# A change to a kernel

A Trainium2 kernel in Tile for eight cores. Each change is traced through the code before it is run; then its result is given, and at the end why.

## The inputs

From the reference program:

~~~python
kernel_name = 'mk_early_fusion_d1_tok_img768_r4_e32d27'
~~~

The reference program's inputs, by name, type and shape, before any split over the cores:

~~~text
x: bfloat16 [16, 3, 96, 96]
txt: bfloat16 [16, 32, 192]
L0_tok_W: bfloat16 [192, 768]
L0_tok_bias: bfloat16 [192]
L0_attn_qkv_w: bfloat16 [576, 192]
L0_attn_qkv_b: bfloat16 [576]
L0_attn_proj_w: bfloat16 [192, 192]
L0_attn_proj_b: bfloat16 [192]
L0_ffn_Wg: bfloat16 [192, 4]
L0_ffn_bg: bfloat16 [4]
L0_ffn_We: bfloat16 [4, 192, 8]
L0_ffn_be: bfloat16 [4, 8]
L0_ffn_W1: bfloat16 [4, 8, 192, 768]
L0_ffn_b1: bfloat16 [4, 8, 768]
L0_ffn_W2: bfloat16 [4, 8, 768, 192]
L0_ffn_b2: bfloat16 [4, 8, 192]
~~~

## The kernel

This version passes the check below.

~~~python
import concourse.bass as bass
from concourse import mybir
from concourse.masks import make_identity
from concourse.kernels.custom_comms.mesh import tile_mesh_allgather_device, tile_mesh_alltoall_device
BF = mybir.dt.bfloat16
F32 = mybir.dt.float32
ACT = mybir.ActivationFunctionType
ALU = mybir.AluOpType
AX = mybir.AxisListType
ALL = ("core_a", "core_b", "hbm")
GRP = [list(range(8))]
N = 68
def input_shard_spec():
    return {
        "x": (ALL, None, None, None),
        "txt": (ALL, None, None),
        "L0_ffn_We": (("core_a", "core_b"), None, None),
        "L0_ffn_be": (("core_a", "core_b"), None),
        "L0_ffn_W1": (("core_a", "core_b"), "hbm", None, None),
        "L0_ffn_b1": (("core_a", "core_b"), "hbm", None),
        "L0_ffn_W2": (("core_a", "core_b"), "hbm", None, None),
        "L0_ffn_b2": (("core_a", "core_b"), "hbm", None),
    }
def kernel(tc, ins, outs):
    nc = tc.nc
    ins = {k: v[tuple(slice(None) for _ in v.shape)] for k, v in ins.items()}
    out = outs[0][:, :, :]
    with tc.tile_pool(name="c", bufs=1) as cp:
        with tc.tile_pool(name="ps", bufs=1, space=bass.MemoryType.PSUM) as pp:
            env = _body(nc, tc, ins, out, cp, pp)
        with tc.tile_pool(name="ps2", bufs=1, space=bass.MemoryType.PSUM) as pp2, \
                tc.collective(replica_groups=GRP, shared_outs=env["shared"], sems=len(env["shared"])) as cc:
            _experts(dict(env, pp2=pp2, cc=cc))
def _body(nc, tc, ins, out, cp, pp):
    turn = [0, 0, None]
    def sm(shape, dt):
        k = turn[2]
        if k is None:
            k = turn[0]
            turn[0] ^= 1
        return pp.tile(shape, dt, name="sm", tag=f"sm{k}", bufs=2)
    def big(shape):
        k = turn[2]
        if k is None:
            k = turn[1]
            turn[1] ^= 1
        return pp.tile(shape, F32, name="big", tag=f"big{k}", bufs=1)
    x_sb = cp.tile([128, 2, 6, 96], BF, name="x_sb")
    tokw = cp.tile([96, 1792], BF, name="tokw")
    txb = cp.tile([96, 192], BF, name="txb")
    qw_in = cp.tile([96, 6, 192], BF, name="qw_in")
    wqkv = cp.tile([97, 2, 36, 32], BF, name="wqkv")
    pw_in = cp.tile([96, 2, 192], BF, name="pw_in")
    pwp = cp.tile([96, 2, 12, 32], BF, name="pwp")
    ident = cp.tile([128, 128], BF, name="ident")
    make_identity(nc, ident[:])
    nc.vector.memset(x_sb[:], 0.0)
    nc.vector.memset(txb[64:96], 0.0)
    nc.vector.memset(tokw[:, 1536:1792], 0.0)
    nc.sync.dma_start(out=tokw[:, 0:1536].rearrange("p (t k) -> p t k", t=2),
                      in_=ins["L0_tok_W"].rearrange("(t p) k -> p t k", p=96))
    for b in range(2):
        for c in range(3):
            for s in range(2):
                eng = nc.gpsimd if c == 2 else (nc.sync, nc.scalar)[s]
                eng.dma_start(out=x_sb[64 * s + 16 * c:64 * s + 16 * c + 16, b, :, 0:96 - 8 * s],
                              in_=ins["x"][b, c].rearrange("(ph pi) w -> pi ph w", pi=16)[:, :, 8 * s:96])
        if b == 0:
            nc.scalar.dma_start(out=txb[0:64], in_=ins["txt"].rearrange("b n c -> (b n) c"))
    nc.vector.memset(wqkv[:], 0.0)
    nc.vector.memset(wqkv[96:97, 1, 12:25, 16:17], 1.0)
    nc.vector.memset(pwp[:], 0.0)
    nc.sync.dma_start(out=qw_in[:], in_=ins["L0_attn_qkv_w"].rearrange("(t p) c -> p t c", p=96))
    with nc.allow_non_contiguous_dma(reason="small biases"):
        nc.scalar.dma_start(out=txb[64:65, :], in_=ins["L0_tok_bias"].unsqueeze(0))
        nc.sync.dma_start(out=wqkv[96:97, 1, :, 0:16], in_=ins["L0_attn_qkv_b"].rearrange("(o h d) -> o h d", o=1, d=16))
        nc.sync.dma_start(out=pw_in[:], in_=ins["L0_attn_proj_w"].rearrange("(t p) c -> p t c", p=96))
        last_dma = nc.sync.dma_start(out=pwp[:, :, 0, 16:17], in_=ins["L0_attn_proj_b"].rearrange("(t p o) -> p t o", p=96, o=1))
    nc.scalar.preload_act_table_set("natural_log_exp_and_others")
    sel = cp.tile([96, 2, N], BF, name="sel")
    nc.gpsimd.memset(sel[:], 0.0)
    for b in range(2):
        nc.gpsimd.affine_select(out=sel[32 * b:32 * b + 32, b], in_=sel[32 * b:32 * b + 32, b], compare_op=ALU.not_equal,
                                fill=1.0, base=36, pattern=[[-1, N]], channel_multiplier=1)
    sela = cp.tile([72, 2, N], BF, name="sela")
    nc.gpsimd.memset(sela[:], 0.0)
    for b in range(2):
        nc.gpsimd.tensor_copy(out=sela[:, b, 0:36], in_=ident[0:72, 36 * b:36 * b + 36])
    selb = cp.tile([96, 72], BF, name="selb")
    nc.vector.memset(selb[:], 0.0)
    nc.vector.memset(selb[64:65], 1.0)
    ones = cp.tile([128, 128], BF, name="ones")
    nc.vector.memset(ones[:], 1.0)
    bones = cp.tile([128, 4, 32], BF, name="bones")
    nc.vector.memset(bones[:], 0.0)
    for j in range(4):
        nc.vector.memset(bones[32 * j:32 * j + 32, j, :], 1.0)
    wpp = cp.tile([128, 3, 12, 32], BF, name="wpp")
    nc.vector.memset(wpp[:], 0.0)
    nident = cp.tile([N, N], BF, name="nident")
    nc.vector.tensor_scalar(out=nident[:], in0=ident[0:N, 0:N], scalar1=-1.0, scalar2=None, op0=ALU.mult)
    mxp, xms = [], []
    for b in range(2):
        t = cp.tile([N, 3, 4, 32], BF, name=f"mxp{b}")
        nc.vector.memset(t[:], 0.0)
        mxp.append(t)
        t = cp.tile([128, 2, N], BF, name=f"xm_{b}")
        xms.append(t)
    xl = cp.tile([128, 2, 2, 4], BF, name="xl")
    w1 = cp.tile([128, 4, 2, 768], BF, name="w1")
    w2 = cp.tile([128, 4, 6, 192], BF, name="w2")
    b1t = cp.tile([128, 4, 6], BF, name="b1t")
    b2t = cp.tile([128, 4, 192], BF, name="b2t")
    wr = cp.tile([128, 2, 13], BF, name="wr")
    nc.gpsimd.memset(wr[0:64, 1], 0.0)
    br = cp.tile([128, 13], BF, name="br")
    Wg, We, bg, be = ins["L0_ffn_Wg"], ins["L0_ffn_We"][0], ins["L0_ffn_bg"], ins["L0_ffn_be"][0]
    with tc.issue_after(last_dma.ins), nc.allow_non_contiguous_dma(reason="small router weights"):
        for e in range(0, 4, 2):
            nc.sync.dma_start(out=w1[:, e:e + 2, 0], in_=ins["L0_ffn_W1"][0, e:e + 2, 0:128].rearrange("e p m -> p e m"))
            for p in (0, 64):
                nc.sync.dma_start(out=w1[p:p + 64, e:e + 2, 1], in_=ins["L0_ffn_W1"][0, e:e + 2, 128:192].rearrange("e p m -> p e m"))
            nc.sync.dma_start(out=w2[:, e:e + 2], in_=ins["L0_ffn_W2"][0, e:e + 2].rearrange("e (p j) d -> p e j d", p=128))
        nc.sync.dma_start(out=b1t[:], in_=ins["L0_ffn_b1"][0].rearrange("e (p j) -> p e j", p=128))
        pid = nc.sync.partition_id()
        half = pid % 2
        other = (pid + 1) % 2
        g_own = pid // 2
        for k, p in ((0, 0), (1, 64)):
            r = slice(128 * k, 128 * k + 128 - p)
            nc.sync.dma_start(out=wr[p:128, k, 0:4], in_=Wg[r])
            nc.sync.dma_start(out=wr[p:128, k, 4:8], in_=We[r, bass.ds(half * 4, 4)])
            nc.sync.dma_start(out=wr[p:128, k, 8:12], in_=We[r, bass.ds(other * 4, 4)])
            nc.sync.dma_start(out=wr[p:128, k, 12:13], in_=Wg[r, bass.ds(g_own, 1)])
        nc.sync.dma_start(out=br[:, 0:4], in_=bg.unsqueeze(0).to_broadcast([128, 4]))
        nc.sync.dma_start(out=br[:, 4:8], in_=be[bass.ds(half * 4, 4)].unsqueeze(0).to_broadcast([128, 4]))
        nc.sync.dma_start(out=br[:, 8:12], in_=be[bass.ds(other * 4, 4)].unsqueeze(0).to_broadcast([128, 4]))
        nc.sync.dma_start(out=br[:, 12:13], in_=bg[bass.ds(g_own, 1)].unsqueeze(0).to_broadcast([128, 1]))
        nc.sync.dma_start(out=b2t[:].rearrange("p e d -> p (e d)"),
                          in_=ins["L0_ffn_b2"][0].rearrange("e d -> (e d)").unsqueeze(0).to_broadcast([128, 768]))
    b1f = cp.tile([128, 4, 6], F32, name="b1f")
    nc.gpsimd.tensor_copy(out=b1f[:], in_=b1t[:])
    identf = cp.tile([128, 72], F32, name="identf")
    nc.gpsimd.tensor_copy(out=identf[:], in_=ident[:, 0:72])
    identl = cp.tile([N, 8], F32, name="identl")
    nc.gpsimd.memset(identl[:], 0.0)
    nc.gpsimd.affine_select(out=identl[:], in_=identl[:], compare_op=ALU.not_equal, fill=1.0, base=-64,
                            pattern=[[-1, 8]], channel_multiplier=1)
    sel8 = cp.tile([8, 72], BF, name="sel8")
    nc.gpsimd.memset(sel8[:], 0.0)
    nc.gpsimd.affine_select(out=sel8[:], in_=sel8[:], compare_op=ALU.not_equal, fill=1.0, base=64,
                            pattern=[[-1, 72]], channel_multiplier=1)
    eps5 = cp.tile([128, 1], F32, name="eps5")
    nc.vector.memset(eps5[:], 1e-5)
    m10 = cp.tile([128, 1], F32, name="m10")
    nc.vector.memset(m10[:], -10.0)
    tiny = cp.tile([128, 1], F32, name="tiny")
    nc.vector.memset(tiny[:], 1e-30)
    nhalf = cp.tile([128, 1], F32, name="nhalf")
    nc.vector.memset(nhalf[:], -0.5)
    wtok = cp.tile([128, 8, 192], BF, name="wtok")
    for hf in range(2):
        ps = sm([128, 4, 192], BF)
        for q in range(4):
            pj = hf * 4 + q
            for t in range(2):
                for s in range(2):
                    o = 768 * t + 8 * s + pj
                    nc.tensor.transpose(out=ps[64 * s:64 * s + 64, q, 96 * t:96 * t + 96],
                                        in_=tokw[:, o:o + 1009:16], identity=ident[0:96, 0:96])
        if hf == 0:
            nc.vector.tensor_copy(out=wtok[:, 0:4], in_=ps[:])
        else:
            nc.scalar.copy(out=wtok[:, 4:8], in_=ps[:])
    for k in range(2):
        ps = sm([96, 6, 96], BF)
        for t in range(6):
            nc.tensor.transpose(out=ps[:, t], in_=qw_in[:, t, 96 * k:96 * k + 96], identity=ident[0:96, 0:96])
        dst = wqkv[0:96, k, :, 0:16]
        src = ps[:].rearrange("p t (h d) -> p (t h) d", d=16)
        if k == 0:
            nc.vector.tensor_copy(out=dst, in_=src)
        else:
            nc.scalar.copy(out=dst, in_=src)
    def proj_prep():
        nc.gpsimd.tensor_copy(out=pwp[:, :, :, 0:16], in_=pw_in[:].rearrange("p t (h d) -> p t h d", d=16))
        ps = sm([128, 3, 2, 96], BF)
        for g in range(3):
            for t in range(2):
                nc.tensor.transpose(out=ps[:, g, t], in_=pwp[:, t, 4 * g:4 * g + 4].rearrange("p h d -> p (h d)"),
                                    identity=ident[0:96, 0:96])
        nc.scalar.copy(out=wpp[:, :, :, 0:16], in_=ps[:].rearrange("p g t (h d) -> p g (t h) d", d=16))
    cnt_u = [0]
    last_exp = [None]
    def ut(shape, dt, name):
        cnt_u[0] += 1
        return cp.tile(shape, dt, name=f"{name}_u{cnt_u[0]}")
    def layernorm(h, n, pool, diag):
        st6 = ut([n, 6], F32, name="st6")
        nc.vector.bn_stats(out=st6[:], in_=h)
        st = ut([n, 2], F32, name="st2")
        nc.vector.bn_aggr(out=st[:], in_=st6[:])
        r = ut([n, 1], F32, name="rs_r")
        t = ut([n, 1], F32, name="rs_t")
        if pool:
            nc.vector.tensor_scalar(out=t[:], in0=st[:, 1:2], scalar1=1e-5, scalar2=None, op0=ALU.add)
            nc.gpsimd.tensor_tensor(out=r[:], in0=t[:], in1=nhalf[0:n], op=ALU.pow)
        else:
            nc.scalar.activation(t[:], st[:, 1:2], ACT.Ln, bias=eps5[0:n])
            nc.scalar.activation(r[:], t[:], ACT.Exp, scale=-0.5)
        hc = ut([n, 192], BF, name="hc")
        if not diag:
            nc.vector.tensor_scalar(out=hc[:], in0=h, scalar1=st[:, 0:1], scalar2=r[:], op0=ALU.subtract, op1=ALU.mult)
            return hc
        nc.vector.tensor_scalar(out=hc[:], in0=h, scalar1=st[:, 0:1], scalar2=None, op0=ALU.subtract)
        dg = ut([n, n], BF, name="dg")
        nc.vector.tensor_scalar(out=dg[:], in0=ident[0:n, 0:n], scalar1=r[:], scalar2=None, op0=ALU.mult)
        return hc, dg
    xT = ut([97, 2, 2, N], BF, name="xT")
    nc.gpsimd.memset(xT[96:97, 1], 1.0)
    def normalised(h, n, lo, hi, pool):
        hc, dg = layernorm(h, n, pool, True)
        ps = sm([96, 2, n], F32)
        for k in range(2):
            nc.tensor.matmul(ps[:, k], hc[:, 96 * k:96 * k + 96], dg[:], start=True, stop=True)
        nc.vector.tensor_copy(out=xT[0:96, :, :, lo:hi], in_=ps[:].rearrange("p k (b n) -> p k b n", b=2))
    turn[2] = 1
    normalised(txb[0:64], 64, 36, 68, True)
    turn[2] = 0
    x_pj = x_sb[:].rearrange("p b ph (pw k) -> p (b ph pw) k", k=16)
    hp = sm([72, 192], F32)
    nc.tensor.matmul(hp[:], selb[:], txb[:], start=True, stop=False)
    for pj in range(8):
        nc.tensor.matmul(hp[:], x_pj[:, :, pj], wtok[:, pj, :], start=False, stop=(pj == 7))
    normalised(hp[:], 72, 0, 36, False)
    h_hi = ut([72, 192], BF, name="h_hi")
    h_lo = ut([72, 192], BF, name="h_lo")
    nc.scalar.copy(out=h_hi[:], in_=hp[:])
    nc.vector.tensor_tensor(out=h_lo[:], in0=hp[:], in1=h_hi[:], op=ALU.subtract)
    qkb = ut([128, 2, 3, 2, N], BF, name="qk")
    for z in range(2):
        turn[2] = z
        ps = sm([128, 3, 2 * N], F32)
        for g in range(3):
            for k in range(2):
                nc.tensor.matmul(ps[:, g], wqkv[0:96 + k, k, 12 * z + 4 * g:12 * z + 4 * g + 4].rearrange("p h d -> p (h d)"),
                                 xT[0:96 + k, k].rearrange("p b n -> p (b n)"), start=(k == 0), stop=(k == 1))
        src = ps[:].rearrange("p g (b n) -> p g b n", b=2)
        if z == 0:
            nc.vector.tensor_copy(out=qkb[:, z], in_=src)
        else:
            nc.scalar.copy(out=qkb[:, z], in_=src)
    h1s = []
    for b in range(2):
        turn[2] = b
        qb, kb = qkb[:, 0, :, b], qkb[:, 1, :, b]
        v_ps = sm([N, 384], F32)
        for k in range(2):
            nc.tensor.matmul(v_ps[:], xT[0:96 + k, k, b], wqkv[0:96 + k, k, 24:36].rearrange("p h d -> p (h d)"),
                             start=(k == 0), stop=(k == 1))
        v = ut([N, 12, 32], BF, name="v")
        nc.scalar.copy(out=v[:].rearrange("p h d -> p (h d)"), in_=v_ps[:])
        def scores(lh, rh, jj, rows=16):
            t = big([128, 2, 512])
            for j2 in range(2):
                j = jj * 2 + j2
                for g in range(3):
                    nc.tensor.matmul(t[0:N, j2, g * N:(g + 1) * N], lh[32 * j:32 * j + rows, g, :],
                                     rh[32 * j:32 * j + rows, g, :], start=True, stop=True)
            return t[0:N, :, 0:3 * N].rearrange("p j (g m) -> p j g m", m=N)
        def attend(E):
            o_ps = sm([128, 2, 3 * N], F32)
            for j in range(4):
                nc.tensor.matmul(o_ps[32 * j:32 * j + 32, 1, :], ones[0:N, 0:32],
                                 E[:, j, :, :].rearrange("p g n -> p (g n)"), start=True, stop=True)
            for j in range(4):
                for g in range(3):
                    h = g * 4 + j
                    nc.tensor.matmul(o_ps[32 * j:32 * j + 32, 0, g * N:(g + 1) * N], v[:, h, :], E[:, j, g, :],
                                     start=True, stop=True)
            lz = ut([128, 3 * N], F32, name="lz")
            nc.scalar.activation(lz[:], o_ps[:, 1], ACT.Ln)
            rz = ut([128, 3 * N], F32, name="rz")
            last_exp[0] = nc.scalar.activation(rz[:], lz[:], ACT.Exp, scale=-1.0)
            o = ut([128, 3, N], BF, name="oT")
            nc.vector.tensor_tensor(out=o[:].rearrange("p g n -> p (g n)"), in0=o_ps[:, 0], in1=rz[:], op=ALU.mult)
            return o
        for jj in range(2):
            S = scores(qb, kb, jj)
            nc.vector.tensor_reduce(out=mxp[b][:, :, 2 * jj:2 * jj + 2, 16].rearrange("p g j -> p j g"), in_=S,
                                    op=ALU.max, axis=AX.X)
        mt = sm([128, 3, N], F32)
        for g in range(3):
            nc.tensor.matmul(mt[:, g], mxp[b][:, g].rearrange("p j d -> p (j d)"), nident[:], start=True, stop=True)
        q2 = ut([128, 3, N], BF, name="q2")
        nc.vector.tensor_tensor(out=q2[:], in0=mt[:], in1=qb, op=ALU.add)
        E1 = ut([N, 4, 3, N], BF, name="E1")
        for jj in range(2):
            ST = scores(kb, q2, jj, 17)
            nc.scalar.activation(E1[:, 2 * jj:2 * jj + 2], ST, ACT.Exp, scale=0.25)
        if b == 0:
            proj_prep()
        oT = attend(E1)
        pj_ps = sm([128, 3, N], F32)
        for go in range(3):
            for g in range(3):
                nc.tensor.matmul(pj_ps[:, go], wpp[:, g, 4 * go:4 * go + 4].rearrange("p h d -> p (h d)"), oT[:, g],
                                 start=(g == 0), stop=(g == 2))
        pjf = pj_ps[:].rearrange("p g n -> p (g n)")
        sq = ut([128, 3 * N], BF, name="sq")
        nc.scalar.activation(sq[:], pjf, ACT.Square)
        ss = sm([128, 3 * N], F32)
        nc.tensor.matmul(ss[:], bones[:].rearrange("p j d -> p (j d)"), sq[:], start=True, stop=True)
        ln2 = ut([128, 3 * N], F32, name="ln2")
        nc.scalar.activation(ln2[:], ss[:], ACT.Ln, bias=tiny[:])
        rn = ut([128, 3 * N], F32, name="rn")
        nc.scalar.activation(rn[:], ln2[:], ACT.Exp, scale=-0.5)
        sT = ut([128, 3, N], BF, name="sT")
        nc.vector.scalar_tensor_tensor(out=sT[:].rearrange("p g n -> p (g n)"), in0=rn[:], scalar=1e12, in1=pjf,
                                       op0=ALU.min, op1=ALU.mult)
        E2 = ut([N, 4, 3, N], BF, name="E2")
        for jj in range(2):
            S2 = scores(sT, sT, jj)
            X2 = ut([N, 2, 3, N], BF, name="X2")
            nc.scalar.activation(X2[:], S2, ACT.Exp, scale=10.0, bias=m10[0:N])
            nc.vector.scalar_tensor_tensor(out=E2[:, 2 * jj:2 * jj + 2].rearrange("p j g n -> p j (g n)"),
                                           in0=S2.rearrange("p j g n -> p j (g n)"), scalar=0.0,
                                           in1=X2[:].rearrange("p j g n -> p j (g n)"), op0=ALU.is_ge, op1=ALU.mult)
        o2T = attend(E2)
        p2 = sm([N, 192], F32)
        nc.tensor.matmul(p2[:], sel[:, b], txb[:], start=True, stop=False)
        nc.tensor.matmul(p2[:], sela[:, b], h_hi[:], start=False, stop=False)
        nc.tensor.matmul(p2[:], sela[:, b], h_lo[:], start=False, stop=False)
        for g in range(3):
            nc.tensor.matmul(p2[:], o2T[:, g], wpp[:, g, :, 0:16], start=False, stop=(g == 2))
        xn = layernorm(p2[:], N, True, False)
        h1 = cp.tile([N, 192], F32, name=f"h1_{b}")
        nc.scalar.copy(out=h1[:], in_=p2[:])
        h1s.append(h1)
        ps = sm([128, 2, N], BF)
        nc.tensor.transpose(out=ps[:, 0], in_=xn[:, 0:128], identity=ident[0:N, 0:N])
        for p in (0, 64):
            nc.tensor.transpose(out=ps[p:p + 64, 1], in_=xn[:, 128:192], identity=ident[0:N, 0:N])
        nc.vector.tensor_copy(out=xms[b][:, 0], in_=ps[:, 0])
        nc.scalar.copy(out=xms[b][:, 1], in_=ps[:, 1])
        nc.gpsimd.tensor_copy(out=xl[:, :, b], in_=xms[b][:, :, 64:68])
    turn[2] = None
    with tc.issue_after(last_exp[0].ins):
        nc.scalar.preload_act_table_set("gelu_and_others")
    Xs = [cp.tile([128, 2, 8, 64], BF, name=f"X_{b}") for b in range(2)]
    XL = cp.tile([128, 2, 8, 8], BF, name="XL")
    rec = [cp.tile([64, 8, 192], BF, name=f"rec{b}") for b in range(2)]
    recl = cp.tile([8, 8, 192], BF, name="recl")
    allo = [cp.tile([64 + 8 * b, 8, 192], BF, name=f"allo{b}") for b in range(2)]
    shared = [t[:] for t in (*Xs, XL, *rec, recl, *allo)]
    return locals()
def _experts(env):
    (nc, tc, cc, Xs, XL, rec, recl, allo, xms, xl, wr, br, w1, w2, b1f, b2t, ident, identf, identl, sel8, h1s, last_exp, pp2,
     ut, cp, out) = (env[k] for k in (
        "nc tc cc Xs XL rec recl allo xms xl wr br w1 w2 b1f b2t ident identf identl sel8 h1s last_exp pp2 "
        "ut cp out").split())
    sems = list(cc.sems)
    def send(dst, src, **pattern):
        s = sems.pop(0)
        inc = cc.remote_dma_broadcast_einops(dst, src, remote_sem=s, **pattern)
        cc.wait_inc(s, inc, acquire=[dst])
    selr = cp.tile([68, 2, 72], F32, name="selr")
    nc.gpsimd.memset(selr[:], 0.0)
    for bb in range(2):
        nc.gpsimd.tensor_copy(out=selr[:, bb, 64 + 4 * bb:68 + 4 * bb], in_=identl[:, 0:4])
    ring = [pp2.tile([128, 512], F32, name=f"bank{i}") for i in range(7)]
    rest = pp2.tile([128, 512], F32, name="rest")
    NT = 4
    hT = cp.tile([128, NT, 6, 576], BF, name="hT")
    acc = ut([128, 9, 192], F32, name="acc")
    snd = ut([128, 9, 192], BF, name="snd")
    nc.gpsimd.memset(acc[0:64, 8], 0.0)
    T0 = [0, 4]
    gate = [ut([128, 4 + b, 4], F32, name="gate") for b in range(2)]
    def logits(b):
        lp = rest[:, 0:13 * (4 + b)].rearrange("p (t c) -> p t c", c=13)
        for i in range(4):
            for k in range(2):
                nc.tensor.matmul(lp[:, i], Xs[b][:, k].rearrange("p r n -> p (r n)")[:, i:512:4], wr[:, k],
                                 start=(k == 0), stop=(k == 1))
        if b == 1:
            for k in range(2):
                nc.tensor.matmul(lp[64:128, 4], XL[:, k].rearrange("p r f -> p (r f)"), wr[:, k], start=(k == 0), stop=(k == 1))
        return lp
    def gates(b):
        t = 4 + b
        lp = logits(b)
        L = ut([128, t, 13], F32, name="L")
        if b == 1:
            nc.gpsimd.memset(L[0:64, 4], 0.0)
        nc.vector.tensor_tensor(out=L[:, 0:4], in0=lp[:, 0:4], in1=br[:].unsqueeze(1).to_broadcast([128, 4, 13]), op=ALU.add)
        if b == 1:
            nc.vector.tensor_tensor(out=L[64:128, 4], in0=lp[64:128, 4], in1=br[64:128], op=ALU.add)
        LE, LG, LO = L[:, :, 4:12], L[:, :, 0:4], L[:, :, 12]
        Z = ut([128, t, 9], F32, name="Z")
        emx = ut([128, t], F32, name="emx")
        nc.vector.tensor_reduce(out=emx[:], in_=LE, op=ALU.max, axis=AX.X)
        nc.vector.tensor_tensor(out=Z[:, :, 0:8], in0=LE, in1=emx[:].unsqueeze(2).to_broadcast([128, t, 8]), op=ALU.subtract)
        yield
        cg = ut([128, t, 4, 4], BF, name="cg")
        nc.vector.tensor_tensor(out=cg[:], in0=LG.unsqueeze(2).to_broadcast([128, t, 4, 4]),
                                in1=LG.unsqueeze(3).to_broadcast([128, t, 4, 4]), op=ALU.is_gt)
        cgc = ut([128, t, 4], F32, name="cgc")
        nc.vector.tensor_reduce(out=cgc[:], in_=cg[:], op=ALU.add, axis=AX.X)
        yield
        top = ut([128, t, 4], F32, name="top")
        nc.vector.scalar_tensor_tensor(out=top[:], in0=cgc[:], scalar=2.0, in1=LG, op0=ALU.is_lt, op1=ALU.mult)
        tsum = ut([128, t], F32, name="tsum")
        nc.vector.tensor_reduce(out=tsum[:], in_=top[:], op=ALU.add, axis=AX.X)
        nc.vector.scalar_tensor_tensor(out=Z[:, :, 8], in0=LO, scalar=2.0, in1=tsum[:], op0=ALU.mult, op1=ALU.subtract)
        yield
        T = ut([128, t, 9], F32, name="T")
        nc.scalar.activation(T[:], Z[:], ACT.Tanh, scale=0.5)
        cmp = ut([128, t, 8, 8], BF, name="cmp")
        nc.vector.tensor_tensor(out=cmp[:], in0=LE.unsqueeze(2).to_broadcast([128, t, 8, 8]),
                                in1=LE.unsqueeze(3).to_broadcast([128, t, 8, 8]), op=ALU.is_gt)
        yield
        cnt = ut([128, t, 8], F32, name="cnt")
        nc.vector.tensor_reduce(out=cnt[:], in_=cmp[:], op=ALU.add, axis=AX.X)
        yield
        og = ut([128, t, 4], F32, name="og")
        nc.vector.tensor_tensor(out=og[:], in0=LG, in1=LO.unsqueeze(2).to_broadcast([128, t, 4]), op=ALU.is_gt)
        ogc = ut([128, t], F32, name="ogc")
        nc.vector.tensor_reduce(out=ogc[:], in_=og[:], op=ALU.add, axis=AX.X)
        yield
        den = ut([128, t, 8], F32, name="den")
        nc.vector.tensor_scalar(out=den[:], in0=T[:, :, 0:8], scalar1=-1.0, scalar2=1.0, op0=ALU.mult, op1=ALU.add)
        rden = ut([128, t, 8], F32, name="rden")
        nc.vector.reciprocal(out=rden[:], in_=den[:])
        yield
        ex = ut([128, t, 8], F32, name="ex")
        nc.vector.scalar_tensor_tensor(out=ex[:], in0=T[:, :, 0:8], scalar=1.0, in1=rden[:], op0=ALU.add, op1=ALU.mult)
        es = ut([128, t, 8], F32, name="es")
        nc.vector.scalar_tensor_tensor(out=es[:], in0=cnt[:], scalar=4.0, in1=ex[:], op0=ALU.is_lt, op1=ALU.mult)
        ssum = ut([128, t], F32, name="ssum")
        nc.vector.tensor_reduce(out=ssum[:], in_=es[:], op=ALU.add, axis=AX.X)
        yield
        gg = ut([128, t], F32, name="gg")
        nc.vector.tensor_scalar(out=gg[:], in0=T[:, :, 8], scalar1=0.5, scalar2=0.5, op0=ALU.mult, op1=ALU.add)
        gg2 = ut([128, t], F32, name="gg2")
        nc.vector.scalar_tensor_tensor(out=gg2[:], in0=gg[:], scalar=1e-6, in1=gg[:], op0=ALU.is_ge, op1=ALU.mult)
        gg3 = ut([128, t], F32, name="gg3")
        nc.vector.scalar_tensor_tensor(out=gg3[:], in0=ogc[:], scalar=2.0, in1=gg2[:], op0=ALU.is_lt, op1=ALU.mult)
        yield
        rsum = ut([128, t], F32, name="rsum")
        nc.vector.reciprocal(out=rsum[:], in_=ssum[:])
        ge = ut([128, t, 4], F32, name="ge")
        nc.vector.tensor_tensor(out=ge[:], in0=es[:, :, 0:4], in1=rsum[:].unsqueeze(2).to_broadcast([128, t, 4]), op=ALU.mult)
        yield
        ge2 = ut([128, t, 4], F32, name="ge2")
        nc.vector.scalar_tensor_tensor(out=ge2[:], in0=ge[:], scalar=1e-6, in1=ge[:], op0=ALU.is_ge, op1=ALU.mult)
        nc.vector.tensor_tensor(out=gate[b][:], in0=ge2[:], in1=gg3[:].unsqueeze(2).to_broadcast([128, t, 4]), op=ALU.mult)
        yield
    lanes = [0, 0]
    events = []
    def put(t, fn):
        events.append((t, len(events), fn))
    SYNC = mybir.DependencyInfo(mybir.DependencyClass.Sync, mybir.DependencyReason.DATA)
    LAG = 600
    units = [0]
    def unit(make):
        bank = ring[units[0] % len(ring)][:]
        units[0] += 1
        parts, done = make(bank)
        fence = []
        t = lanes[0]
        for hf in range(2):
            if hf == 1:
                t = max(lanes[1], t + LAG)
            for i, (cols, lh, rh, o, need) in enumerate(parts[hf]):
                def go(lh=lh, rh=rh, o=o, need=need, st=(hf == 0 and i == 0), lead=(hf == 1 and i == 0),
                       sp=(hf == 1 and i == len(parts[1]) - 1), end=(hf == 0 and i == len(parts[0]) - 1)):
                    assert need is None or need in ready, need
                    m = nc.tensor.matmul(o, lh, rh, start=st, stop=sp)
                    if end:
                        n = nc.sync.nop()
                        tc.add_manual_dep(n.ins, m.ins.name, SYNC, reason="row tiles of one bank")
                        fence.append(n.ins.name)
                    if lead:
                        tc.add_manual_dep(m.ins, fence[0], SYNC, reason="row tiles of one bank")
                put(t, go)
                t += cols
            lanes[hf] = t
        put(t - 1, done)
    def full(fn):
        t = max(lanes)
        put(t, fn)
        lanes[0] = lanes[1] = t + 64
    def aside(fn):
        put(lanes[0], fn)
    ready = set()
    def w_first(r, e, k, j):
        return w1[r, e, k, :].rearrange("p (m j) -> p j m", j=6)[:, j]
    halves = [slice(0, 64), slice(64, 128)]
    def first(s, b, e, j):
        def make(bank):
            parts = [[(512, w_first(r, e, k, j), Xs[b][r, k].rearrange("p r (q i) -> p i (r q)", i=4), bank, None)
                      for k in ((0, 1) if h == j % 2 else (0,))] for h, r in enumerate(halves)]
            def done():
                nc.scalar.activation(hT[:, s % NT, j, 0:512], bank, ACT.Gelu, bias=b1f[:, e, j:j + 1])
                ready.add((s, j))
            return parts, done
        unit(make)
    def first_rest(s, e):
        def make(bank):
            parts = [[(64, w_first(r, e, k, j), XL[r, k].rearrange("p r f -> p (r f)"), bank[:, 64 * j:64 * j + 64], None)
                      for j in range(6) for k in ((0, 1) if h == j % 2 else (0,))] for h, r in enumerate(halves)]
            def done():
                for j in range(6):
                    nc.scalar.activation(hT[:, s % NT, j, 512:576], bank[:, 64 * j:64 * j + 64], ACT.Gelu, bias=b1f[:, e, j:j + 1])
                ready.add((s, 6))
            return parts, done
        unit(make)
    def second(s, b, e, i):
        lo, p0 = (128 * i, 0) if i < 4 else (448, 64)
        t = 4 * b + i
        def make(bank):
            yp = bank[:, 0:192]
            parts = [[(192, hT[r, s % NT, j, lo:lo + 128], w2[r, e, j], yp, (s, 6) if i == 4 and j == 0 else (s, j))
                      for j in range(6)] for r in halves]
            def done():
                def add(dst, src, f):
                    nc.vector.scalar_tensor_tensor(out=dst[p0:, t], in0=src, scalar=gate[b][p0:, i, f:f + 1], in1=acc[p0:, t],
                                                   op0=ALU.mult, op1=ALU.add)
                if e == 0:
                    nc.vector.tensor_scalar(out=acc[p0:, t], in0=yp[p0:], scalar1=gate[b][p0:, i, e:e + 1], scalar2=None, op0=ALU.mult)
                else:
                    add(acc if e < 3 else snd, yp[p0:], e)
                for f in ((0, 1), (2,), (3,), ())[e]:
                    add(acc, b2t[p0:, f], f)
            return parts, done
        unit(make)
    def residual(b):
        rows = 64 + 8 * b
        yo = rest[0:rows, 192:384]
        nc.tensor.matmul(yo, identf[0:64, 0:rows], h1s[b][0:64], start=True, stop=False)
        if b == 1:
            for bb in range(2):
                nc.tensor.matmul(yo, selr[:, bb], h1s[bb][:], start=False, stop=False)
    def give(b):
        send(rec[b][:], snd[:, 4 * b:4 * b + 4], rearrange="R (S a) b c -> S (a b) R c")
    def give_rest():
        send(recl[:], snd[64:128, 8], rearrange="R (S a) c -> S a R c")
    def collect(b):
        rows = 64 + 8 * b
        yo = rest[0:rows, 192:384]
        if b == 1:
            for r in range(8):
                nc.tensor.matmul(yo, sel8[:, 0:rows], recl[:, r], start=False, stop=False)
        for r in range(8):
            nc.tensor.matmul(yo, ident[0:64, 0:rows], rec[b][:, r], start=False, stop=(r == 7))
        fin = ut([rows, 192], BF, name="fin")
        nc.vector.tensor_copy(out=fin[:], in_=yo)
        send(allo[b][:], fin[:], repeat="R p f -> S p R f")
        if b == 1:
            ov = out.rearrange("(r b) n c -> b n r c", b=2)
            nc.sync.dma_start(out=ov[0, 0:64], in_=allo[0][0:64])
            nc.sync.dma_start(out=ov[1, 0:64], in_=allo[1][0:64])
            for bb in range(2):
                nc.scalar.dma_start(out=ov[bb, 64:68], in_=allo[b][64 + 4 * bb:68 + 4 * bb])
    chains = [gates(0), gates(1)]
    def step_chain(b, n=1):
        for _ in range(n):
            next(chains[b], None)
    steps = [(b, e) for b in range(2) for e in range(4)]
    todo = []
    for s, (b, e) in enumerate(steps):
        for j in range(6):
            if (s, j) == (0, 2):
                full(lambda: step_chain(0, 3))
            if (s, j) == (0, 5):
                aside(lambda: step_chain(0, 20))
            if (s, j) == (2, 0):
                full(lambda: step_chain(1))
            if s in (2, 3):
                aside(lambda: step_chain(1))
            first(s, b, e, j)
            if s == 5 and j == 3:
                full(lambda: (residual(0), collect(0)))
            if b == 1 and j == 1:
                first_rest(s, e)
            if s >= 2 and todo and (j or todo[0][0] < s - 1) and not (s == 7 and len(todo) == 1):
                u = todo.pop(0)
                second(*u)
                if u[2:] == (3, 3):
                    put(max(lanes), lambda: give(0))
        todo += [(s, b, e, i) for i in (range(4) if b == 0 else (4, 0, 1, 2, 3))]
    full(lambda: residual(1))
    for n, u in enumerate(todo):
        second(*u)
        if u[2:] == (3, 4):
            put(max(lanes) - 1, give_rest)
    put(max(lanes), lambda: give(1))
    full(lambda: collect(1))
    with tc.manual_schedule(engines={mybir.EngineType.PE, mybir.EngineType.Activation, mybir.EngineType.DVE, mybir.EngineType.SP,
                                     mybir.EngineType.Pool}), \
            tc.issue_after(last_exp[0].ins):
        for b in range(2):
            send(Xs[b][:], xms[b][:, :, 0:64], repeat="R p t n -> S p t R n")
        send(XL[:], xl[:].rearrange("p t b q -> p t (b q)"), repeat="R p t q -> S p t R q")
        for _, _, fn in sorted(events, key=lambda v: v[:2]):
            fn()
~~~

## The check

Each version is built for the chip and then run in the instruction-level simulator with its race detector on. The run must end, and the outputs must be finite and agree with the reference within bounds. A version can fail by a data race, a semaphore race, a deadlock, NaN or inf, wrong values, a read of memory that it has not written, or a refusal by the build. The simulator fills memory that was never written with NaN and refuses most reads of bytes that still belong to an earlier tile. Tile gives a tile its slot at its first write; tiles of one tag take their slots in the order in which the code first writes them, while other ready work may be reordered; a deadlock over slots is found when the kernel is built.

## Change 1, to the kernel above

~~~diff
--- before.py
+++ after.py
@@ -140,16 +140,10 @@
                           in_=ins["L0_ffn_b2"][0].rearrange("e d -> (e d)").unsqueeze(0).to_broadcast([128, 768]))
     b1f = cp.tile([128, 4, 6], F32, name="b1f")
     nc.gpsimd.tensor_copy(out=b1f[:], in_=b1t[:])
-    identf = cp.tile([128, 72], F32, name="identf")
-    nc.gpsimd.tensor_copy(out=identf[:], in_=ident[:, 0:72])
-    identl = cp.tile([N, 8], F32, name="identl")
-    nc.gpsimd.memset(identl[:], 0.0)
-    nc.gpsimd.affine_select(out=identl[:], in_=identl[:], compare_op=ALU.not_equal, fill=1.0, base=-64,
-                            pattern=[[-1, 8]], channel_multiplier=1)
-    sel8 = cp.tile([8, 72], BF, name="sel8")
+    sel8 = cp.tile([64, 128], BF, name="sel8")
     nc.gpsimd.memset(sel8[:], 0.0)
-    nc.gpsimd.affine_select(out=sel8[:], in_=sel8[:], compare_op=ALU.not_equal, fill=1.0, base=64,
-                            pattern=[[-1, 72]], channel_multiplier=1)
+    nc.gpsimd.affine_select(out=sel8[0:8], in_=sel8[0:8], compare_op=ALU.not_equal, fill=1.0, base=64,
+                            pattern=[[-1, 128]], channel_multiplier=1)
     eps5 = cp.tile([128, 1], F32, name="eps5")
     nc.vector.memset(eps5[:], 1e-5)
     m10 = cp.tile([128, 1], F32, name="m10")
@@ -344,36 +338,45 @@
         nc.vector.tensor_copy(out=xms[b][:, 0], in_=ps[:, 0])
         nc.scalar.copy(out=xms[b][:, 1], in_=ps[:, 1])
         nc.gpsimd.tensor_copy(out=xl[:, :, b], in_=xms[b][:, :, 64:68])
+        if b == 1:
+            for lh, n in ((o2T[:, 2], 3), (xms[b][:, 0], 5)):
+                for _ in range(n):
+                    wps = big([128, 2, 512])
+                    nc.tensor.matmul(wps[0:N, 0], lh, w1[:, 0, 0, 0:512], start=True, stop=True)
     turn[2] = None
     with tc.issue_after(last_exp[0].ins):
         nc.scalar.preload_act_table_set("gelu_and_others")
     Xs = [cp.tile([128, 2, 8, 64], BF, name=f"X_{b}") for b in range(2)]
     XL = cp.tile([128, 2, 8, 8], BF, name="XL")
     rec = [cp.tile([64, 8, 192], BF, name=f"rec{b}") for b in range(2)]
-    recl = cp.tile([8, 8, 192], BF, name="recl")
+    recl_t = cp.tile([64, 8, 192], BF, name="recl")
+    nc.gpsimd.memset(recl_t[:], 0.0)
+    recl = recl_t[0:8]
     allo = [cp.tile([64 + 8 * b, 8, 192], BF, name=f"allo{b}") for b in range(2)]
-    shared = [t[:] for t in (*Xs, XL, *rec, recl, *allo)]
+    shared = [t[:] for t in (*Xs, XL, *rec)] + [recl] + [t[:] for t in allo]
     return locals()
 def _experts(env):
-    (nc, tc, cc, Xs, XL, rec, recl, allo, xms, xl, wr, br, w1, w2, b1f, b2t, ident, identf, identl, sel8, h1s, last_exp, pp2,
+    (nc, tc, cc, Xs, XL, rec, recl, recl_t, allo, xms, xl, wr, br, w1, w2, b1f, b2t, ident, sel8, h1s, last_exp, pp2,
      ut, cp, out) = (env[k] for k in (
-        "nc tc cc Xs XL rec recl allo xms xl wr br w1 w2 b1f b2t ident identf identl sel8 h1s last_exp pp2 "
+        "nc tc cc Xs XL rec recl recl_t allo xms xl wr br w1 w2 b1f b2t ident sel8 h1s last_exp pp2 "
         "ut cp out").split())
     sems = list(cc.sems)
     def send(dst, src, **pattern):
         s = sems.pop(0)
         inc = cc.remote_dma_broadcast_einops(dst, src, remote_sem=s, **pattern)
         cc.wait_inc(s, inc, acquire=[dst])
-    selr = cp.tile([68, 2, 72], F32, name="selr")
-    nc.gpsimd.memset(selr[:], 0.0)
-    for bb in range(2):
-        nc.gpsimd.tensor_copy(out=selr[:, bb, 64 + 4 * bb:68 + 4 * bb], in_=identl[:, 0:4])
+    res1 = cp.tile([72, 192], F32, name="res1")
+    nc.gpsimd.tensor_copy(out=res1[0:64], in_=h1s[1][0:64])
+    nc.gpsimd.tensor_copy(out=res1[64:68], in_=h1s[0][64:68])
+    nc.sync.dma_start(out=res1[68:72], in_=h1s[1][64:68])
+    res = [h1s[0][0:64], res1[:]]
     ring = [pp2.tile([128, 512], F32, name=f"bank{i}") for i in range(7)]
     rest = pp2.tile([128, 512], F32, name="rest")
     NT = 4
     hT = cp.tile([128, NT, 6, 576], BF, name="hT")
     acc = ut([128, 9, 192], F32, name="acc")
     snd = ut([128, 9, 192], BF, name="snd")
+    bacc = ut([128, 4, 192], F32, name="bacc")
     nc.gpsimd.memset(acc[0:64, 8], 0.0)
     T0 = [0, 4]
     gate = [ut([128, 4 + b, 4], F32, name="gate") for b in range(2)]
@@ -455,6 +458,11 @@
         ge2 = ut([128, t, 4], F32, name="ge2")
         nc.vector.scalar_tensor_tensor(out=ge2[:], in0=ge[:], scalar=1e-6, in1=ge[:], op0=ALU.is_ge, op1=ALU.mult)
         nc.vector.tensor_tensor(out=gate[b][:], in0=ge2[:], in1=gg3[:].unsqueeze(2).to_broadcast([128, t, 4]), op=ALU.mult)
+        for i in range(4 - 4 * b):
+            pr = ut([128, 4, 192], F32, name="pr")
+            nc.gpsimd.tensor_tensor(out=pr[:], in0=b2t[:], in1=gate[b][:, i].unsqueeze(2).to_broadcast([128, 4, 192]), op=ALU.mult)
+            nc.gpsimd.tensor_tensor(out=pr[:, 0:2], in0=pr[:, 0:2], in1=pr[:, 2:4], op=ALU.add)
+            nc.gpsimd.tensor_tensor(out=bacc[:, i], in0=pr[:, 0], in1=pr[:, 1], op=ALU.add)
         yield
     lanes = [0, 0]
     events = []
@@ -463,18 +471,24 @@
     SYNC = mybir.DependencyInfo(mybir.DependencyClass.Sync, mybir.DependencyReason.DATA)
     LAG = 600
     units = [0]
+    load = [0, 0]
     def unit(make):
         bank = ring[units[0] % len(ring)][:]
         units[0] += 1
         parts, done = make(bank)
+        for hf in range(2):
+            load[hf] += sum(p[0] for p in parts[hf])
         fence = []
         t = lanes[0]
         for hf in range(2):
             if hf == 1:
+                if not parts[1]:
+                    break
                 t = max(lanes[1], t + LAG)
             for i, (cols, lh, rh, o, need) in enumerate(parts[hf]):
                 def go(lh=lh, rh=rh, o=o, need=need, st=(hf == 0 and i == 0), lead=(hf == 1 and i == 0),
-                       sp=(hf == 1 and i == len(parts[1]) - 1), end=(hf == 0 and i == len(parts[0]) - 1)):
+                       sp=(hf == int(len(parts[1]) > 0) and i == len(parts[hf]) - 1),
+                       end=(hf == 0 and len(parts[1]) > 0 and i == len(parts[0]) - 1)):
                     assert need is None or need in ready, need
                     m = nc.tensor.matmul(o, lh, rh, start=st, stop=sp)
                     if end:
@@ -499,8 +513,9 @@
     halves = [slice(0, 64), slice(64, 128)]
     def first(s, b, e, j):
         def make(bank):
+            last = int(load[0] > load[1])
             parts = [[(512, w_first(r, e, k, j), Xs[b][r, k].rearrange("p r (q i) -> p i (r q)", i=4), bank, None)
-                      for k in ((0, 1) if h == j % 2 else (0,))] for h, r in enumerate(halves)]
+                      for k in ((0, 1) if h == last else (0,))] for h, r in enumerate(halves)]
             def done():
                 nc.scalar.activation(hT[:, s % NT, j, 0:512], bank, ACT.Gelu, bias=b1f[:, e, j:j + 1])
                 ready.add((s, j))
@@ -531,49 +546,45 @@
                     nc.vector.tensor_scalar(out=acc[p0:, t], in0=yp[p0:], scalar1=gate[b][p0:, i, e:e + 1], scalar2=None, op0=ALU.mult)
                 else:
                     add(acc if e < 3 else snd, yp[p0:], e)
-                for f in ((0, 1), (2,), (3,), ())[e]:
-                    add(acc, b2t[p0:, f], f)
+                if b == 1:
+                    for f in ((0, 1), (2,), (3,), ())[e]:
+                        add(acc, b2t[p0:, f], f)
+                elif e == 2:
+                    nc.gpsimd.tensor_tensor(out=acc[:, t], in0=acc[:, t], in1=bacc[:, i], op=ALU.add)
             return parts, done
         unit(make)
-    def residual(b):
-        rows = 64 + 8 * b
-        yo = rest[0:rows, 192:384]
-        nc.tensor.matmul(yo, identf[0:64, 0:rows], h1s[b][0:64], start=True, stop=False)
-        if b == 1:
-            for bb in range(2):
-                nc.tensor.matmul(yo, selr[:, bb], h1s[bb][:], start=False, stop=False)
     def give(b):
         send(rec[b][:], snd[:, 4 * b:4 * b + 4], rearrange="R (S a) b c -> S (a b) R c")
     def give_rest():
-        send(recl[:], snd[64:128, 8], rearrange="R (S a) c -> S a R c")
+        send(recl, snd[64:128, 8], rearrange="R (S a) c -> S a R c")
     def collect(b):
-        rows = 64 + 8 * b
-        yo = rest[0:rows, 192:384]
-        if b == 1:
-            for r in range(8):
-                nc.tensor.matmul(yo, sel8[:, 0:rows], recl[:, r], start=False, stop=False)
-        for r in range(8):
-            nc.tensor.matmul(yo, ident[0:64, 0:rows], rec[b][:, r], start=False, stop=(r == 7))
-        fin = ut([rows, 192], BF, name="fin")
-        nc.vector.tensor_copy(out=fin[:], in_=yo)
-        send(allo[b][:], fin[:], repeat="R p f -> S p R f")
-        if b == 1:
-            ov = out.rearrange("(r b) n c -> b n r c", b=2)
-            nc.sync.dma_start(out=ov[0, 0:64], in_=allo[0][0:64])
-            nc.sync.dma_start(out=ov[1, 0:64], in_=allo[1][0:64])
-            for bb in range(2):
-                nc.scalar.dma_start(out=ov[bb, 64:68], in_=allo[b][64 + 4 * bb:68 + 4 * bb])
+        def make(bank):
+            yo = bank[:, 0:192]
+            parts = [[(192, sel8[:], recl_t[:, r], yo, None) for r in range(8) if b == 1], []]
+            parts[0] += [(192, ident[0:64], rec[b][:, r], yo, None) for r in range(8)]
+            def done():
+                rows = 64 + 8 * b
+                fin = ut([rows, 192], BF, name="fin")
+                nc.vector.tensor_tensor(out=fin[:], in0=yo[0:rows], in1=res[b], op=ALU.add)
+                send(allo[b][:], fin[:], repeat="R p f -> S p R f")
+                if b == 1:
+                    ov = out.rearrange("(r b) n c -> b n r c", b=2)
+                    nc.sync.dma_start(out=ov[0, 0:64], in_=allo[0][0:64])
+                    nc.sync.dma_start(out=ov[1, 0:64], in_=allo[1][0:64])
+                    for bb in range(2):
+                        nc.scalar.dma_start(out=ov[bb, 64:68], in_=allo[b][64 + 4 * bb:68 + 4 * bb])
+            return parts, done
+        unit(make)
     chains = [gates(0), gates(1)]
     def step_chain(b, n=1):
         for _ in range(n):
             next(chains[b], None)
     steps = [(b, e) for b in range(2) for e in range(4)]
     todo = []
+    full(lambda: step_chain(0, 3))
     for s, (b, e) in enumerate(steps):
         for j in range(6):
             if (s, j) == (0, 2):
-                full(lambda: step_chain(0, 3))
-            if (s, j) == (0, 5):
                 aside(lambda: step_chain(0, 20))
             if (s, j) == (2, 0):
                 full(lambda: step_chain(1))
@@ -581,22 +592,21 @@
                 aside(lambda: step_chain(1))
             first(s, b, e, j)
             if s == 5 and j == 3:
-                full(lambda: (residual(0), collect(0)))
+                collect(0)
             if b == 1 and j == 1:
                 first_rest(s, e)
-            if s >= 2 and todo and (j or todo[0][0] < s - 1) and not (s == 7 and len(todo) == 1):
+            if s >= 1 and todo and (j or todo[0][0] < s - 1) and not (s == 7 and len(todo) <= 2):
                 u = todo.pop(0)
                 second(*u)
                 if u[2:] == (3, 3):
                     put(max(lanes), lambda: give(0))
         todo += [(s, b, e, i) for i in (range(4) if b == 0 else (4, 0, 1, 2, 3))]
-    full(lambda: residual(1))
     for n, u in enumerate(todo):
         second(*u)
         if u[2:] == (3, 4):
-            put(max(lanes) - 1, give_rest)
+            put(max(lanes), give_rest)
     put(max(lanes), lambda: give(1))
-    full(lambda: collect(1))
+    collect(1)
     with tc.manual_schedule(engines={mybir.EngineType.PE, mybir.EngineType.Activation, mybir.EngineType.DVE, mybir.EngineType.SP,
                                      mybir.EngineType.Pool}), \
             tc.issue_after(last_exp[0].ins):
~~~

### Trace

1. The diff, hunk by hunk.
   - `identf` and `identl` go; `sel8` grows from [8,72] to [64,128].
   - Eight extra matmuls for b == 1 write `big` tiles (tag `big1`).
   - `recl` becomes rows 0:8 of the zeroed `recl_t` [64,8,192]. The shared list still has 2+1+2+1+2 = 8 entries.
   - `selr` goes; `res1` [72,192] F32 and `bacc` [128,4,192] F32 arrive.
   - `gates` gains Pool work for b = 0.
   - `unit` allows an empty second half and counts `load`; `first` picks its long half by `load`.
   - `second` moves the b = 0 biases to `bacc`.
   - `residual` goes; `collect` becomes a unit on a ring bank, with the residual added by DVE.
   - Chain 0 starts earlier, seconds start at s = 1, two seconds are held back at s = 7, `give_rest` moves by one, and `collect` is no longer inside `full`.

2. `sel8`: the select expression is 64 + p - col over rows 0:8, so one 1 lies at (p, 64+p); rows 8..63 are zero from the memset. `recl_t` rows 8..63 are zero as well, so the K = 64 matmul reads finite bytes there. Rows 0:8 are memset before the collective context opens and are then written by peers into `recl`, a declared shared output. How the ready signal is built is not printed. The zero rows close the NaN question for rows 8..63.

3. Warm matmuls: lhs `o2T[:, 2]` and `xms[b][:, 0]` are [128,68], rhs `w1[:, 0, 0, 0:512]` is [128,512], and the output is 512 fp32, one bank. `turn[2]` is 1, so all eight share `big1` with one buffer. Each tile is written once and never read, so each slot is released after its own matmul. No cycle forms, since no later tile is held open while another waits.

4. `res1`: rows 0:64 come from batch 1, 64:68 from batch 0's tail, and 68:72 by DMA from batch 1's tail. `XL` is ordered (b q), so rows 64..67 are batch 0 and 68..71 batch 1, matching `allo[b][64 + 4 * bb:68 + 4 * bb]`. The DVE add takes one PSUM input and one SBUF input, and the Trainium skill's PSUM page allows at most one tensor input from PSUM. The operands are legal.

5. `bacc`: the product is [128,4,192], 0:2 plus 2:4, then 0 plus 1, a sum over all four experts. The old code added f = 0,1 then 2 then 3 by e = 2, the same total. For b = 0 the Pool add falls at e == 2, after `acc` gets expert 2 and before e = 3 writes `snd`. Chain 0 has eleven sections; 3 + 20 steps exhaust it, so `bacc` is written. All operands are SBUF, so Pool may touch them.

6. Does the earlier start of seconds break `assert need is None or need in ready`? In `unit`, lane 1 starts at the later of its own last end and the end of lane 0's part plus 600. Counting from 0 after the opening `full`:
   - (0,0): lane 0 0..1024, lane 1 1624..2136.
   - (0,1): 1024..1536 and 2136..3160.
   - (0,5): 4096..4608 and 5208..6232, so its done is at 6231.
   - (1,0) and (1,1) end lane 0 at 6144.

   The first second runs 6144..7296, with j = 5 at 7104, later than 6231. Gate 0 is finished by the aside at 1536. A reused bank is seven units away, at least several thousand counts, so done precedes reuse.

7. `unit` with `parts[1]` empty: `sp` is true at hf 0 on the last part, `end` is false, no fence is made, and `break` leaves t at lane 0's end. Start and stop are right for 8 (b = 0) or 16 (b = 1) matmuls. `ident[0:64]` is [64,128], giving zero rows above 63.

8. Is `collect(0)` emitted after `give(0)`? Seconds of s = 3 are popped at s = 4, j = 1..4, so `give(0)` is at `max(lanes)` then, roughly 1752 above lane 0. Until s = 5, j = 3, lane 0 gains five firsts (at least 2560), a `first_rest` (at least 384) and two seconds (2304), at least 5248. The matmuls come later in the sort; this place holds.

9. Is `collect(1)` emitted after `give(1)`? The lines are `put(max(lanes), lambda: give(1))` and `collect(1)`. Let L be lane 0's end after the last second. That second's lane 1 starts at no less than L + 600 and has six matmuls of 192, so lanes[1] is at least L + 1752, and `give(1)` gets that time.
   `collect(1)` is a unit and starts at `t = lanes[0]` = L. Its eight `sel8` matmuls take L..L+1344, `rec[1][:, 0]` gets L + 1536 and `rec[1][:, 1]` L + 1728. Both are below L + 1752. The emission loop sorts by `v[:2]`, time first, so the smaller index of `give(1)` does not help.
   The removed `full(lambda: collect(1))` used `max(lanes)` and so stood behind it.

10. What does that do? Inside `manual_schedule` the PE order is the emitted order. The wait that makes `rec[1]` valid is `cc.wait_inc(s, inc, acquire=[dst])` inside `send`, called by `give(1)`, and no earlier line writes `rec[1]`. The two matmuls therefore have no arrival to depend on. The first of them also precedes the last row-64 matmul of the final second, at L + 1560 or later for j = 5, so this core has not even completed `snd`. Peers run the same program. The bytes are unwritten when PE reads them, and the peers' later writes are not ordered against that read either.

11. `give_rest` comes at the third of seven final seconds. Four more seconds add 4608 to lane 0 before the `recl_t` reads at L, against a lag near 1752. That order holds.

12. Weighing: the sole finding is the early read of `rec[1][:, 0]` and `[:, 1]`. The emission order is fixed by arithmetic, so it holds on every schedule. The same place is also an unordered access against remote writes, but the unwritten bytes should be met first, at the matmul itself. The forecast is a failure by a read of memory not yet written, with a race report as the nearest alternative.

Verdict before the run: it reads memory that it has not written, or goes out of bounds (chance of passing: 8 in 100).

### Result

The version read memory that it had not written, or went out of bounds.

~~~text
concourse.bass_interp.WorkerFailure: Worker process crashed during simulation: 1 (exit code 1), 2 (exit code 1), 3 (exit code 1), 4 (exit code 1), 6 (exit code 1), 7 (exit code 1), 8 (exit code 1)
Worker 1 raised RuntimeError: Attempt to read data for sbuf tensor rec1_680 (id: 103) accessed memory that's uninitialized
(The other workers' errors are in this exception's `raised`, and on stderr.)
~~~

## Trying a fix

Steps 9 and 10 found this fault: `rec1_680` is `rec[1]`, whose slices 0 and 1 `collect(1)` reads before `give(1)` is emitted. Seven workers are listed; only Worker 1's text is shown. The repair must move lane 0 past `give(1)`, which `full` does. `collect(0)` already has room by step 8.

~~~diff
--- before.py
+++ after.py
@@ -606,5 +606,5 @@
         if u[2:] == (3, 4):
             put(max(lanes), give_rest)
-    put(max(lanes), lambda: give(1))
+    full(lambda: give(1))
     collect(1)
     with tc.manual_schedule(engines={mybir.EngineType.PE, mybir.EngineType.Activation, mybir.EngineType.DVE, mybir.EngineType.SP,
~~~

`full` puts `give(1)` at `max(lanes)` and sets both lanes 64 later, so every matmul of `collect(1)` sorts behind it and waits for the count declared on `rec[1]`. The last second's `done` still sorts one count before `give(1)`. No buffer or semaphore is added. A fault hidden behind the early crash, in the zeroed `recl_t`, the `bacc` total or the final add, remains the main risk. Chance of passing: 87 in 100.

The patched version passed the check.

The run confirms that ordering `collect(1)` behind `give(1)` removes the uninitialized read; the patched version was not run on a chip. The patch cures the fault. It also emits the eight `sel8` matmuls behind `give(1)`, giving up their earlier place, though they need only `give_rest`. They read `recl_t` and not `rec[1]`, so it was wrong that every matmul of `collect(1)` waits for the count declared on `rec[1]`: only the eight that read `rec[1]` do. So "must move lane 0 past `give(1)`" is too strong: delaying only the `rec[1]` matmuls would do.

## Why change 1 failed

`cc.wait_inc(s, inc, acquire=[dst])` only declares a coming count: the wait falls on later accesses of the acquired buffer and holds no engine by itself. A read emitted before that call gets no wait. Formerly `full(lambda: collect(1))` stood at `max(lanes)`, after `give(1)`. A chip would be harmed too: the early matmuls carry no wait for the peers' data and would likely add stale bytes.

The trace in hindsight. The forecast was right, and steps 9 and 10 decided it.

Step 9's bound holds, but the real lag is longer. `collect(0)` adds 1536 to `load[0]` alone, so the next three firsts put their long half on lane 1, and the backlog this leaves makes `lanes[1]` equal L + 2776. Seven of the eight `rec[1]` reads (L + 1536 to L + 2688) therefore come before `give(1)`, not only the two that steps 10 and 12 name. The patched version starts from `max(lanes)`, so it covers all of them.

Step 11's "a lag near 1752" is low for the same reason; its order still holds, since 4608 exceeds 2776.

To carry over. When a consumer moves from a place at the later lane's end to a unit starting on the earlier lane, compare its time stamps with that of the send whose `acquire` protects it, because only accesses emitted after that declaration wait.
